# A change to a kernel

A Trainium2 kernel in raw Bass. Each change is traced through the code before it is run; then its result is given, and at the end why.

## The inputs

From the reference program:

~~~python
kernel_name = 'mk_gnn_preln_d1_gnn_r8_a548f8'
~~~

The reference program's inputs, by name, type and shape:

~~~text
x: float32 [6250, 256]
src: int32 [206250]
dst: int32 [206250]
edge_attr_32: float32 [206250, 32]
L0_gnn_W_n2m: float32 [128, 256]
L0_gnn_W_r2m: float32 [128, 32]
L0_gnn_Wl: float32 [128, 128]
L0_gnn_bl: float32 [128]
L0_gnn_Wr: float32 [128, 128]
L0_gnn_br: float32 [128]
L0_gnn_We: float32 [128, 128]
L0_gnn_att: float32 [8, 16]
L0_gnn_bias: float32 [128]
L0_gnn_W_m2n: float32 [256, 128]
~~~

## The kernel

This version passes the check below. Parts that the changes do not touch are left out, as marked.

~~~python
from contextlib import ExitStack
import numpy as np
import concourse.bass as bass
from concourse import mybir
FP32, BF16, I32 = mybir.dt.float32, mybir.dt.bfloat16, mybir.dt.int32
ALU, ACT, AX = mybir.AluOpType, mybir.ActivationFunctionType, mybir.AxisListType
P = 128
N, D_NODE, D_MSG, D_RBF, HEADS = 6250, 256, 128, 32, 8
D_HEAD = D_MSG // HEADS
E = 206250
TILES = 4
GROUP = TILES * P
SPLIT = 2
PIECE = GROUP // SPLIT
PT = TILES // SPLIT
PIECES = -(-E // PIECE)
OVERLAP = PIECES * PIECE - E
WINDOWS = -(-N // P)
LAST_ROWS = N - (WINDOWS - 1) * P
STEPS = -(-(PIECES + WINDOWS - 1) // SPLIT)
PARTS = 3
HC = D_HEAD + 2
MSG = HEADS * HC
CNT = MSG + 1
AGG = CNT + D_RBF
# ... lines 26 to 30 left out
SLOPE = 0.2
RING = 24
# ... lines 33 to 38 left out
WALK = SPLIT * MASK_ROWS
META_ROWS = WALK - (WINDOWS - 1)
CHUNKS = -(-MASK_ROWS // P)
LAG = BATCH + 9
ROWS = BATCH * HEADS
# ... lines 44 to 48 left out
XCHUNKS = 6
WRING = 4
FB = 7
FBATCH = WINDOWS // FB
# ... lines 53 to 62 left out
def inside(j, count):
    return not isinstance(j, int) or 0 <= j < count
def one(k):
    return slice(k, k + 1) if isinstance(k, int) else bass.DynSlice(k, 1)
def entries(nc, engine, tab, k, top):
    at_k = slice(SPLIT * k, SPLIT * k + SPLIT) if isinstance(k, int) else bass.DynSlice(SPLIT * k, SPLIT)
    _, values = nc.values_load_multi_w_load_instructions(
# ... lines 70 to 82 left out
def gat_kernel(nc, x, src, dst, edge_attr, W_n2m, W_r2m, Wl, bl, Wr, br, We, att, bias, W_m2n, out):
    xl_table = nc.dram_tensor("xl_table", (WINDOWS * P + 1, D_MSG), FP32, kind="Internal").ap()
# ... lines 85 to 87 left out
    with ExitStack() as ctx:
        def sb(name, shape, dt=FP32):
            return ctx.enter_context(nc.sbuf_tensor(name, shape, dt))
        xr_parts = sb("xr_parts", [P, WINDOWS, PARTS, D_MSG], BF16)
        ident = sb("ident", [P, P])
        ident16 = sb("ident16", [P, P], BF16)
# ... lines 94 to 100 left out
        W_outT = sb("W_outT", [P, D_NODE])
        bias_col = sb("bias_col", [P, 1])
        minus_slot = sb("minus_slot", [P, MASK_ROWS * TILES])
        src_tab = sb("src_tab", [P, MASK_ROWS * TILES], I32)
        win_tab = sb("win_tab", [1, WALK], I32)
        edge_tab = sb("edge_tab", [1, WALK], I32)
        banks = ctx.enter_context(nc.psum_tensor("banks", [P, 8, 512], FP32))
        prologue(nc, banks, xl_table, meta_dram, slot_dram, masks_dram,
                 (x, src, dst, W_n2m, W_r2m, Wl, bl, Wr, br, We, att, bias, W_m2n),
                 xr_parts, ident, ident16, ones, iota_n, node_of, att_bc, att_pad, Wc, Wc2, W_outT,
                 bias_col, minus_slot, src_tab, win_tab, edge_tab)
# ... lines 112 to 118 stand in the diff
             bias_col, minus_slot, src_tab, win_tab, edge_tab):
    x, src, dst, W_n2m, W_r2m, Wl, bl, Wr, br, We, att, bias, W_m2n = inputs
    full_w = WINDOWS - 1
    xc = full_w // XCHUNKS
    full_p = PIECES - 1
    real = PIECE - OVERLAP
    with ExitStack() as ctx:
        def sb(name, shape, dt=FP32):
            return ctx.enter_context(nc.sbuf_tensor(name, shape, dt))
        def sem(name):
            return ctx.enter_context(nc.semaphore(name))
        x_sb = sb("x_sb", [P, WINDOWS, D_NODE])
# ... lines 131 to 133 left out
        rows = sb("rows", [P, CHUNKS, SPLIT, 3, PIECE], I32)
        pads = rows[0:META_ROWS - PIECES, 0, 0]
# ... lines 136 to 179 left out
        x_in = [sem(f"x_in{i}") for i in range(XCHUNKS + 1)]
        masks_out = sem("masks_out")
        meta_out, far_out, slots_out, halo_in = map(sem, ("meta_out", "far_out", "slots_out", "halo_in"))
        lr_out = [sem(f"lr_out{i}") for i in range(WRING)]
        weights_in, lasts_in = map(sem, ("weights_in", "lasts_in"))
        rows_in = [sem(f"rows_in{i}") for i in range(CHUNKS)]
        ones_ready, ident_zero, ident_ready, iotas_int, iotas_ready, pads_ready, x_tail_zero, far_ready = map(
            sem, ("ones_ready", "ident_zero", "ident_ready", "iotas_int", "iotas_ready", "pads_ready",
                  "x_tail_zero", "far_ready"))
        root_ready, ident16_ready, wT_done, wT_ready, w_prod, w_copied = map(
            sem, ("root_ready", "ident16_ready", "wT_done", "wT_ready", "w_prod", "w_copied"))
        ends_set, runs_ready, starts_ready, firsts_ready, masks_ready = map(
            sem, ("ends_set", "runs_ready", "starts_ready", "firsts_ready", "masks_ready"))
        halo_set, head_set, pad_set, att_placed, w2_set, w2_ready = map(
            sem, ("halo_set", "head_set", "pad_set", "att_placed", "w2_set", "w2_ready"))
        lasts_ready, lasts_spread, counted, clipped, first_ready, begun_ready, walk_spread, walk_done, \
            tabs_ready = map(sem, ("lasts_ready", "lasts_spread", "counted", "clipped", "first_ready",
                                   "begun_ready", "walk_spread", "walk_done", "tabs_ready"))
        col_set, col_ready, base_ready, piece_ready, keys_ready, conv_ready, slots_ready, tab_done, tab_copied = map(
            sem, ("col_set", "col_ready", "base_ready", "piece_ready", "keys_ready", "conv_ready", "slots_ready",
                  "tab_done", "tab_copied"))
        bn_done, mv_done, var_done, std_done, rstd_done, shift_done = map(
            sem, ("bn_done", "mv_done", "var_done", "std_done", "rstd_done", "shift_done"))
        h_ready, hT_done, hT_ready, proj_done, lr_ready, hi_ready, rest_ready, mid_ready, lo_ready = map(
            sem, ("h_ready", "hT_done", "hT_ready", "proj_done", "lr_ready", "hi_ready", "rest_ready", "mid_ready",
                  "lo_ready"))
        ctx.callback(nc.all_engine_barrier, sems_to_clear=range(x_in[0].num, lo_ready.num + 1))
        block = ctx.enter_context(nc.Block())
# ... lines 208 to 219 left out
        def _(sp):
# ... lines 221 to 225 left out
            sp.dma_start(meta_dram[full_p, 1, 0:OVERLAP].rearrange("(k a) -> k a", a=1),
                         bass.AP(dst.tensor, E - real, [[0, OVERLAP], [1, 1]])).then_inc(meta_out, 16)
# ... lines 228 to 268 left out
        def _(pool):
            nc.gpsimd.memset(ones[:], 1.0).then_inc(ones_ready, 1)
            nc.gpsimd.memset(ident[:], 0.0).then_inc(ident_zero, 1)
            nc.gpsimd.memset(x_sb[:, full_w, :], 0.0).then_inc(x_tail_zero, 1)
            nc.gpsimd.memset(pads[:, 0], NO_ROW).then_inc(pads_ready, 1)
            nc.gpsimd.memset(pads[:, 1:3], NO_NODE).then_inc(pads_ready, 1)
            nc.gpsimd.memset(keys[:, :, 0:1], -float(NO_NODE)).then_inc(halo_set, 1)
            nc.gpsimd.memset(keys[:, :, GROUP + 1:GROUP + 2], -float(NO_NODE)).then_inc(halo_set, 1)
            nc.gpsimd.iota(iota_ni[:], pattern=[[1, P]], base=0, channel_multiplier=0).then_inc(iotas_int, 1)
            nc.gpsimd.iota(iota_si, pattern=[[1, WALK]], base=0, channel_multiplier=0).then_inc(iotas_int, 1)
            nc.gpsimd.iota(iota_wi[:], pattern=[[0, 1]], base=0, channel_multiplier=1).then_inc(iotas_int, 1)
            nc.gpsimd.iota(entry_ci[:], pattern=[[SPLIT * P, CHUNKS], [1, SPLIT]], base=0, channel_multiplier=SPLIT
                           ).then_inc(iotas_int, 1)
            nc.gpsimd.memset(of_head[:], 1.0).then_inc(head_set, 1)
            nc.gpsimd.memset(att_pad[:], 0.0).then_inc(pad_set, 1)
            pool.wait_ge(head_set, 1)
            nc.gpsimd.affine_select(out=of_head[:], in_=of_head[:], compare_op=ALU.is_ge, fill=0.0, base=0,
                                    pattern=[[-D_HEAD, HEADS]], channel_multiplier=1).then_inc(head_set, 1)
            pool.wait_ge(head_set, 2)
            nc.gpsimd.affine_select(out=of_head[:], in_=of_head[:], compare_op=ALU.is_ge, fill=0.0, base=D_HEAD - 1,
                                    pattern=[[D_HEAD, HEADS]], channel_multiplier=-1).then_inc(head_set, 1)
            pool.wait_ge(ident_zero, 1)
            nc.gpsimd.affine_select(out=ident[:], in_=ident[:], compare_op=ALU.not_equal, fill=1.0, base=0,
                                    pattern=[[-1, P]], channel_multiplier=1).then_inc(ident_ready, 1)
            pool.wait_ge(ident_ready, 1)
            nc.gpsimd.tensor_copy(ident16[:], ident[:]).then_inc(ident16_ready, 1)
            pool.wait_ge(piece_ready, 2)
            pool.wait_ge(meta_out, 16 * n_meta)
            for c, r in enumerate(chunk_rows):
                for q in range(SPLIT):
                    i = c * SPLIT + q
                    pool.indirect_dma_start(out=rows[0:r, c, q].rearrange("p i e -> p (i e)"), out_offset=None,
                                            in_=meta_dram.rearrange("g i e -> g (i e)"),
                                            in_offset=bass.IndirectOffsetOnAxis(ap=piece_col[0:r, i:i + 1], axis=0)
                                            ).then_inc(rows_in[c], 16)
            for w, s, r in sweep(pool, 0, WRING, WINDOWS - 2, WINDOWS + 2, WRING, WRING):
                if inside(w, WINDOWS):
                    pool.wait_ge(lr_ready, w + 1)
                    nc.gpsimd.tensor_copy(parts_of(xr_parts, w, 0), lr_sb[:, s, D_MSG:]).then_inc(hi_ready, 1)
                if inside(w - 1, WINDOWS):
                    pool.wait_ge(rest_ready, w)
                    nc.gpsimd.tensor_copy(parts_of(xr_parts, w - 1, 1), rest[:, (s - 1) % WRING]).then_inc(mid_ready, 1)
                if inside(w - 2, WINDOWS):
                    pool.wait_ge(mid_ready, w - 1)
                    nc.gpsimd.tensor_tensor(parts_of(xr_parts, w - 2, 2), rest[:, (s - 2) % WRING],
                                            parts_of(xr_parts, w - 2, 1), ALU.subtract).then_inc(lo_ready, 1)
        @block.scalar
        def _(act):
# ... lines 317 to 352 left out
            for w, s, _ in sweep(act, -2, WRING, WINDOWS - 2, WINDOWS, WRING, WRING):
                if inside(w + 2, WINDOWS):
                    if inside(w, WINDOWS):
                        act.wait_ge(hT_done, w + 1)
                    nc.scalar.activation(h[:, s % 2], at(x_sb, w + 2), ACT.Relu, bias=shift[:, one(w + 2)],
                                         scale=rstd[:, one(w + 2)]).then_inc(h_ready, 1)
# ... lines 359 to 365 left out
        def _(pe):
            pe.wait_ge(ones_ready, 1)
            pe.wait_ge(lasts_ready, 1)
            part = PIECES // 2
# ... lines 370 to 382 left out
            for c, r in enumerate(chunk_rows):
                for q in range(SPLIT):
                    i, e = c * SPLIT + q, c * P * SPLIT + q
                    mm = nc.tensor.matmul(col_ps[0:r, i:i + 1], begun[:, e:c * P * SPLIT + r * SPLIT:SPLIT],
# ... lines 387 to 399 left out
            for c, r in enumerate(chunk_rows):
# ... lines 401 to 403 left out
                for t in range(TILES):
                    i, q = divmod(t, SPLIT)
                    for n, of in enumerate((minus_rows, src_rows)):
                        mm = nc.tensor.transpose(tab_ps[c % 2 * 2 + n][:, t, 0:r],
# ... lines 408 to 429 left out
        def _(dve):
# ... lines 431 to 451 left out
            part = PIECES // 2
# ... lines 453 to 461 left out
            nc.vector.tensor_tensor(first_entry[:], first[:], node_of[0:WINDOWS], ALU.add).then_inc(first_ready, 1)
# ... lines 463 to 466 left out
            for ps, cols in col_parts:
                nc.vector.tensor_scalar(win_col[ps, cols], col_ps[ps, cols], -1.0, None, ALU.add).then_inc(col_ready, 1)
# ... lines 469 to 473 left out
            for i in (0, 1):
                nc.vector.tensor_scalar(walk[0:1, 0, i * WALK // 2:(i + 1) * WALK // 2], cps[i][0:1, 0:WALK // 2],
                                        -1.0, None, ALU.add).then_inc(walk_done, 1)
# ... lines 477 to 484 left out
            for c, r in enumerate(chunk_rows):
# ... lines 486 to 488 left out
                for q in range(SPLIT):
                    i, e = c * SPLIT + q, slice(q * PIECE, (q + 1) * PIECE)
                    nc.vector.tensor_scalar(keys[0:r, c, 1 + q * PIECE:1 + (q + 1) * PIECE], rows[0:r, c, q, 1],
                                            minus_base[0:r, i:i + 1], None, ALU.add).then_inc(keys_ready, 1)
                    nc.vector.tensor_scalar(minus_rows[0:r, c % 2, e], rows[0:r, c, q, 2], -1.0,
                                            plus_base[0:r, i:i + 1], ALU.mult, ALU.add).then_inc(conv_ready, 1)
# ... lines 495 to 516 left out
            nc.vector.tensor_scalar(var_eps[:], mv[:, :, 1], EPS, None, ALU.add).then_inc(var_done, 1)
# ... lines 518 to 529 left out
            nc.vector.tensor_scalar(far_row[:], far_sign[:], -FAR, None, ALU.add).then_inc(far_ready, 2)
# ... lines 531 to 535 left out
            for w in range(WINDOWS + 1):
                if w < WINDOWS:
# ... lines 538 to 541 left out
                    nc.vector.tensor_tensor(lr_sb[:, w % WRING], proj_ps[w % 2][:, 0:2 * D_MSG], lr_bias[:], ALU.add
                                            ).then_inc(lr_ready, 1)
                if w >= 1:
# ... lines 545 to 547 left out
                    nc.vector.tensor_tensor(rest[:, (w - 1) % WRING], lr_sb[:, (w - 1) % WRING, D_MSG:],
                                            xr_parts[:, w - 1, 0], ALU.subtract).then_inc(rest_ready, 1)
                if w in masks_made:
                    i = masks_made.index(w)
                    c, q = divmod(i, SPLIT)
                    r = chunk_rows[c]
                    if i == 0:
                        dve.wait_ge(halo_in, 16 * 6)
# ... lines 556 to 562 stand in the diff
        def sem(name):
            return ctx.enter_context(nc.semaphore(name))
        rbf = sb("rbf", [P, RING, TILES * D_RBF])
        slot_bc = sb("slot_bc", [P, SRING, GROUP], BF16)
        masks = sb("masks", [P, MRING, MASKS], BF16)
        xl_g = sb("xl_g", [P, RING, TILES, D_MSG])
# ... lines 569 to 572 left out
        distance = sb("distance", [P, TILES, P])
        onehot = sb("onehot", [P, 2, TILES, P])
        msg = sb("msg", [P, 2, TILES, AGG])
# ... lines 576 to 589 left out
        z_ps = [banks[:, h, 0:PIECE] for h in range(SPLIT)]
        rbfT_ps, LT_ps = banks[:, 2, 0:P], [banks[:, 3 + 3 * par, 0:PIECE] for par in (0, 1)]
        turned = banks[:, 4].rearrange("p (i c r) -> p i c r", i=2, c=PT)
        w_ps = banks[:, 4].rearrange("p (i t r) -> p i t r", i=2, t=TILES)[:, 0]
        wm_ps = banks[:, 4].rearrange("p (i t r) -> p t r i", i=2, t=TILES)
        U_ps = banks[:, 5, 0:AGG], banks[:, 2, P:P + AGG]
        ends_ps = banks[0:1, 7].rearrange("p (i r) -> p i r", i=4)
        ends_back, factor_ps = banks[:, 7, 0:2], banks[:, 7, 8:8 + HEADS]
        loads = [sem(f"loads{i}") for i in range(RING)]
        slots_in = [sem(f"slots_in{i}") for i in range(SRING)]
        gathers = [sem(f"gathers{i}") for i in range(RING)]
        masks_in = [sem(f"masks_in{i}") for i in range(MRING)]
        FULL, GATHERED = SPLIT * 16, TILES * 16
# ... lines 603 to 614 stand in the diff
        first, last_turn = -2, STEPS + LAG + 1
        looped = (4 * BATCH - 1, STEPS - 2)
        FORTH, BACK, ENDS, CHAIN, SPREAD, RAISE, TURN, SCALE, RESCALE = 1, 2, 3, 4, 5, 6, 7, 8, 9
        def batch_at(s, r, piece):
            return None if (s - piece) % BATCH else r * (UNROLL // BATCH) + (s - piece) // BATCH - 1
# ... lines 620 to 625 left out
        @block.sync
        def _(sp):
            for k, s, r in sweep(sp, 0, 4 * BATCH, STEPS, MASK_ROWS, UNROLL, UNROLL):
                if inside(k, STEPS):
                    if inside(k - RING, STEPS):
                        sp.wait_ge(attr_ready, TICK * (k - RING + 1))
                    for h, e in enumerate(entries(nc, mybir.EngineType.SP, edge_tab, k, E - PIECE)):
                        sp.dma_start(rbf[:, s % RING, h * PT * D_RBF:(h + 1) * PT * D_RBF],
                                     edge_attr[bass.DynSlice(e, PIECE), :].rearrange("(p i) k -> p (i k)", i=PT)
                                     ).then_inc(loads[s % RING], 16)
                    if inside(k - SRING, STEPS):
# ... lines 637 to 642 stand in the diff
                for h in range(SPLIT):
# ... lines 644 to 649 stand in the diff
                if k >= RING:
                    pool.wait_ge(msg_ready, TICK * (k - RING + 1))
                for t in range(TILES):
                    e = TILES * k + t
                    pool.indirect_dma_start(out=xl_g[:, k % RING, t], out_offset=None, in_=xl_table,
                                            in_offset=bass.IndirectOffsetOnAxis(ap=src_tab[:, e:e + 1], axis=0)
                                            ).then_inc(gathers[k % RING], 16)
        @block.tensor
        def _(pe):
            pe.wait_ge(set_up, SET_UP)
            for k, s, r in sweep(pe, first, *looped, last_turn, UNROLL, UNROLL):
                if inside(k, STEPS):
# ... lines 662 to 666 left out
                    for h in range(SPLIT):
                        for part in range(PARTS):
                            nc.tensor.matmul(z_ps[h], parts_of(xr_parts, w[h], part),
# ... lines 670 to 676 left out
                    for h in range(SPLIT):
                        for i in range(PT):
                            mm = nc.tensor.matmul(z_ps[h][:, i::PT], xl_g[:, s % RING, i * SPLIT + h], ident[:],
                                                  start=False, stop=i == PT - 1)
                        mm.then_inc(z_done, 2 + h)
                if inside(k + 1, STEPS):
# ... lines 683 to 688 left out
                    nc.tensor.transpose(rbfT_ps, rbf[:, n], ident[:]).then_inc(rbfT_done, 1)
                b = batch_at(s, r, ENDS)
                if has(b):
                    at_m = ((s - ENDS) // BATCH - 1) % MRING
                    pe.wait_ge(run_done, b + 1)
                    if inside(b - 1, BATCHES):
                        pe.wait_ge(factor_ready, b)
                    for i, column in enumerate((run_max[:, 0:1], run_max[:, PIECE - 1:PIECE], masks[:, at_m, 0:1],
                                                masks[:, at_m, LAST - 1:LAST])):
                        unit = ident if i < 2 else ident16
                        mm = nc.tensor.matmul(ends_ps[:, i], column,
                                              unit[:].rearrange("p (h k d) -> p d k h", h=SPLIT, k=BATCH),
                                              start=True, stop=True)
                    mm.then_inc(ends_done, 1)
                b = batch_at(s, r, SPREAD)
                if has(b):
                    pe.wait_ge(ends_listed, 2 * b + 2)
                    for i in (0, 1):
                        mm = nc.tensor.matmul(ends_back[:, i:i + 1], end_row[:, i], ones[0:1, 0:1],
                                              start=True, stop=True)
                    mm.then_inc(back_done, 1)
                if inside(k - 1, STEPS):
# ... lines 711 to 716 left out
                    for h in range(SPLIT):
                        mm = nc.tensor.matmul(LT_ps[par][h * ROWS:(h + 1) * ROWS],
                                              att_pad[:, ROWS - HEADS - i * HEADS:2 * ROWS - HEADS - i * HEADS],
                                              uT[:, n, h * PIECE:(h + 1) * PIECE], start=i == 0, stop=last)
                    mm.then_inc(L_done, 1)
                if inside(k - LAG, STEPS):
# ... lines 723 to 726 left out
                    for h in range(SPLIT):
# ... lines 728 to 731 left out
                        for i in range(PT):
                            t = i * SPLIT + h
                            mm = nc.tensor.matmul(U_ps[h], onehot[:, j % 2, t], msg[:, j % 2, t],
                                                  start=i == 0, stop=i == PT - 1)
                        mm.then_inc(agg_done, 1 + h)
                b = batch_at(s, r, TURN)
                if has(b):
                    pe.wait_ge(weight_ready, b + 1)
                    pe.wait_ge(last_ready, b + 1)
                    if inside(b - 1, BATCHES):
                        pe.wait_ge(msg_ready, TICK * BATCH * b)
                    for i in range(PT):
                        nc.tensor.transpose(turned[:, 0, i], low[:, i::PT], ident[:])
                        mm = nc.tensor.transpose(turned[:, 1, i], last_max[:, i::PT], ident[:])
                    mm.then_inc(wT_done, 1)
                    pe.wait_ge(shrink_ready, b + 1)
                    nc.tensor.matmul(factor_ps, ones[0:1, :], shrink[:], start=True, stop=True).then_inc(spread_done, 1)
        @block.scalar
        def _(act):
            for k, s, r in sweep(act, first, *looped, last_turn, UNROLL, UNROLL):
                b = batch_at(s, r, TURN)
                if has(b):
                    act.wait_ge(below_ready, b + 1)
                    nc.scalar.activation(low[:], low[:], ACT.Exp).then_inc(weight_ready, 1)
                b = batch_at(s, r, SCALE)
                if has(b):
                    act.wait_ge(spread_done, b + 1)
                    if inside(b - 1, BATCHES):
                        act.wait_ge(node_saved, 2 * b)
                        node = last_node[:, ((s - SCALE) // BATCH - 2) % 3]
                        nc.scalar.activation(factor[:], factor_ps, ACT.Identity, bias=node[:, 1:2], scale=node[:, 0:1]
                                             ).then_inc(factor_ready, 1)
# ... lines 764 to 766 left out
                if inside(k - LAG + 1, STEPS):
                    if inside(k - LAG, STEPS):
                        act.wait_ge(oh_ready, TICK * (k - LAG + 1))
                    for t in range(TILES):
                        nc.scalar.activation(distance[:, t], iota_n[:], ACT.Abs,
                                             bias=minus_slot[:, one(TILES * (k - LAG + 1) + t)]).then_inc(dist_ready, 1)
# ... lines 773 to 803 left out
        def _(dve):
# ... lines 805 to 809 left out
            for k, s, r in sweep(dve, first, *looped, last_turn, UNROLL, UNROLL):
                a = k - LAG - 1
                if isinstance(k, int) and 0 <= k < ACC_PARTS:
                    part = WINDOWS // ACC_PARTS
                    nc.vector.memset(acc[:, k * part:(k + 1) * part], 0.0).then_inc(acc_zero, 1)
                if inside(k + 2, STEPS):
                    n, q = (s + 2) % 4, (s + 2) % SRING
                    dve.wait_ge(slots_in[q], (r * (UNROLL // SRING) + (s + 2) // SRING + 1) * 16)
                    if inside(k - 2, STEPS):
                        dve.wait_ge(z_done, Z * (k - 1))
# ... lines 820 to 825 left out
                    if (s + 2) % BATCH == BATCH - 1:
                        b = r * (UNROLL // BATCH) + (s + 2) // BATCH
                        dve.wait_ge(ohT_ready, k + 3)
                        if inside(b - 3, BATCHES):
                            dve.wait_ge(factor_ready, b - 1)
# ... lines 831 to 836 left out
                if inside(a, STEPS):
                    if isinstance(a, int) and a == 0:
                        dve.wait_ge(acc_zero, ACC_PARTS)
                    if (s - LAG - 1) % BATCH == 0:
                        b = r * (UNROLL // BATCH) + (s - LAG - 1) // BATCH
                        if inside(b - 1, BATCHES):
                            dve.wait_ge(rescaled, b)
# ... lines 844 to 850 left out
                if inside(k - LAG + 1, STEPS):
                    row = slice(m % BATCH * HEADS, (m % BATCH + 1) * HEADS)
                    if m % BATCH == 0:
                        b = r * (UNROLL // BATCH) + (s - LAG + 1) // BATCH
                        dve.wait_ge(wT_done, b + 1)
# ... lines 856 to 880 left out
                if has(b):
                    at_m = ((s - BACK) // BATCH - 1) % MRING
                    dve.wait_ge(forth_done, b + 1)
                    nc.vector.tensor_tensor_scan(run_max[:, ::-1], masks[:, at_m, PIECE:0:-1], forth[:, ::-1], -BIG,
                                                 ALU.add, ALU.max).then_inc(run_done, 1)
                b = batch_at(s, r, CHAIN)
                if has(b):
                    par = (s - CHAIN) // BATCH % 2 ^ 1
                    found, old, new = by_head(seq_in[:]), by_head(seq_max[:, 1 - par]), by_head(seq_max[:, par])
                    nc.vector.tensor_copy(found[:, :, 0:1], old[:, :, SEQ - 1:SEQ]).then_inc(seq_ready, 1)
# ... lines 891 to 894 left out
                    nc.vector.tensor_tensor_scan(seq_max[:, par, ::-1], seq_cut[:, HEADS * SEQ:0:-1],
                                                 seq_forth[:, ::-1], -BIG, ALU.add, ALU.max).then_inc(seq_done, 1)
# ... lines 897 to 904 left out
                if has(b):
                    par, at_m = (s - RAISE) // BATCH % 2 ^ 1, ((s - RAISE) // BATCH - 1) % MRING
                    dve.wait_ge(ends_ready, b + 1)
                    nc.vector.scalar_tensor_tensor(out=forth[:], in0=masks[:, at_m, FIRST:FIRST + PIECE],
                                                   scalar=ends[:, 0:1], in1=run_max[:], op0=ALU.add, op1=ALU.max
                                                   ).then_inc(firsts_raised, 1)
                    dve.wait_ge(firsts_raised, b + 1)
                    nc.vector.scalar_tensor_tensor(out=run_max[:], in0=masks[:, at_m, LAST:LAST + PIECE],
                                                   scalar=ends[:, 1:2], in1=forth[:], op0=ALU.add, op1=ALU.max
# ... lines 914 to 916 left out
                    nc.vector.scalar_tensor_tensor(out=last_max[:], in0=masks[:, at_m, 1:MASK], scalar=-1.0 / BIG,
                                                   in1=run_max[:], op0=ALU.mult, op1=ALU.mult).then_inc(last_ready, 1)
                b = batch_at(s, r, RESCALE)
                if has(b) and inside(b - 1, BATCHES):
                    dve.wait_ge(factor_ready, b + 1)
                    dve.wait_ge(added, TICK * (a + 1))
                    last = acc[:, one(w_sum[SPLIT - 1]), 0:MSG].rearrange("p a (h c) -> p (a h) c", c=HC)
                    nc.vector.tensor_tensor(last, last, factor[:].unsqueeze(2).broadcast_to([P, HEADS, HC]), ALU.mult
                                            ).then_inc(rescaled, 1)
def finale(nc, banks, x, xl_table, xr_parts, ident, ident16, att_bc, Wc, W_outT, bias_col, acc, out):
    with ExitStack() as ctx:
        def sb(name, shape, dt=FP32):
# ... lines 929 to 940 stand in the diff
        z = sb("z_loop", [P, FB, D_MSG])
        relu_z = sb("relu_z", [P, FB, D_MSG])
        u = sb("u_loop", [P, FB, D_MSG])
        u_att = sb("u_att_loop", [P, FB, D_MSG])
        loop_logit = sb("loop_logit", [P, FB, HEADS])
        top = sb("top", [P, FB, HEADS])
        falls = sb("falls", [P, 2, FB, HEADS])
        weights = sb("weights", [P, 2, FB, HEADS])
        total_old = sb("total_old", [P, FB, HEADS])
        total = sb("total", [P, FB, HEADS])
        inv_total = sb("inv_total", [P, FB, HEADS])
        shares = sb("shares", [P, 2, FB, HEADS])
        old = sb("old", [P, 2, FB, D_MSG])
        own = sb("own", [P, 2, FB, D_MSG])
        gatT = sb("gatT", [P, FB, P])
# ... lines 956 to 996 stand in the diff
            nc.gpsimd.memset(Wc4[:], 0.0).then_inc(w4_set, 1)
            pool.wait_ge(w4_set, 1)
# ... lines 999 to 1071 stand in the diff
                return ap.rearrange("p w (h d) -> p w h d", h=HEADS)
            def spread(ap):
                return ap.unsqueeze(3).broadcast_to([P, FB, HEADS, D_HEAD])
            def of(b):
                return acc[:, b * FB:(b + 1) * FB]
# ... lines 1077 to 1095 stand in the diff
            nc.vector.reciprocal(inv_deg[:], deg[:]).then_inc(inv_done, 1)
# ... lines 1097 to 1102 stand in the diff
                in1=acc[:, :, 0:MSG].rearrange("p w (h c) -> p w h c", c=HC)[:, :, :, HC - 1], op0=ALU.mult, op1=ALU.add
                ).then_inc(node_max_done, 1)
            for b in range(-1, FBATCH):
                n = b + 1
                if b >= 0:
                    dve.wait_ge(weights_done, b + 1)
                    nc.vector.tensor_tensor(total_old[:], sums_of(b)[:, :, :, D_HEAD], weights[:, 0], ALU.mult
                                            ).then_inc(told_done, 1)
                    dve.wait_ge(told_done, b + 1)
                    nc.vector.tensor_tensor(total[:], total_old[:], weights[:, 1], ALU.add).then_inc(total_done, 1)
# ... lines 1113 to 1115 left out
                    nc.vector.tensor_tensor(shares[:], weights[:],
                                            inv_total[:].unsqueeze(1).broadcast_to([P, 2, FB, HEADS]), ALU.mult
                                            ).then_inc(shares_done, 1)
                    dve.wait_ge(shares_done, b + 1)
                    if b >= 2:
                        dve.wait_ge(gatT_done, b - 1)
                    nc.vector.tensor_tensor(heads(old[:, b % 2]), sums_of(b)[:, :, :, 0:D_HEAD], spread(shares[:, 0]),
                                            ALU.mult).then_inc(old_done, 1)
                    dve.wait_ge(xl_loaded[b % 2], (b // 2 + 1) * 16)
                    nc.vector.tensor_tensor(heads(own[:, b % 2]), heads(xl_in[:, b % 2]), spread(shares[:, 1]),
                                            ALU.mult).then_inc(own_done, 1)
                if n < FBATCH:
                    dve.wait_ge(z_done, n + 1)
                    dve.wait_ge(xl_loaded[n % 2], (n // 2 + 1) * 16)
# ... lines 1130 to 1139 stand in the diff
                                                   op0=ALU.mult, op1=ALU.add).then_inc(u_done, 1)
                    dve.wait_ge(u_done, n + 1)
                    nc.vector.tensor_tensor(u_att[:], u[:], att_bc[:].unsqueeze(1).broadcast_to([P, FB, D_MSG]),
                                            ALU.mult).then_inc(att_done, 1)
                    dve.wait_ge(att_done, n + 1)
                    nc.vector.tensor_reduce(loop_logit[:], heads(u_att[:]), AX.X, ALU.add).then_inc(logit_done, 1)
                    dve.wait_ge(logit_done, n + 1)
                    dve.wait_ge(node_max_done, 1)
                    nc.vector.tensor_tensor(top[:], loop_logit[:], node_max[:, n * FB:(n + 1) * FB], ALU.max).then_inc(top_done, 1)
                    dve.wait_ge(top_done, n + 1)
# ... lines 1150 to 1156 stand in the diff
    import concourse.bacc as bacc
    from concourse.bass_utils import run_bass_kernel_spmd as run
    nc = bacc.Bacc("TRN2", target_bir_lowering=False, num_devices=1)
    arrays, args = {}, []
    for name in _INS:
        a = np.ascontiguousarray(inputs[name])
        arrays[f"in_{name}"] = a
        args.append(nc.dram_tensor(f"in_{name}", a.shape, mybir.dt.from_np(a.dtype), kind="ExternalInput").ap())
    args.append(nc.dram_tensor("out_0", (N, D_NODE), FP32, kind="ExternalOutput").ap())
    gat_kernel(nc, *args)
    return run(nc, [arrays], core_ids=[0]).results[0]["out_0"]
~~~

## The check

Each version is built for the chip and then run in the instruction-level simulator with its race detector on. The run must end, and the outputs must be finite and agree with the reference within bounds. A version can fail by a data race, a semaphore race, a deadlock, NaN or inf, wrong values, a read of memory that it has not written, or a refusal by the build. The simulator fills memory that was never written with NaN and refuses most reads of bytes that still belong to an earlier tile.

## Change 1, to the kernel above

~~~diff
--- before.py
+++ after.py
@@ -112,7 +112,7 @@
         acc = sb("acc", [P, WINDOWS, AGG])
         edge_loop(nc, banks, xl_table, slot_dram, masks_dram, edge_attr,
                   xr_parts, ident, ident16, ones, iota_n, node_of, att_pad, Wc2, minus_slot, src_tab, win_tab,
-                  edge_tab, acc)
+                  edge_tab, acc, x, out)
         finale(nc, banks, x, xl_table, xr_parts, ident, ident16, att_bc, Wc, W_outT, bias_col, acc, out)
 def prologue(nc, banks, xl_table, meta_dram, slot_dram, masks_dram, inputs,
              xr_parts, ident, ident16, ones, iota_n, node_of, att_bc, att_pad, Wc, Wc2, W_outT,
@@ -556,7 +556,7 @@
                     masks_of(masks_b[0:r, c, q], keys[0:r, c, q * PIECE:(q + 1) * PIECE + 2], i + 1)
 def edge_loop(nc, banks, xl_table, slot_dram, masks_dram, edge_attr,
               xr_parts, ident, ident16, ones, iota_n, node_of, att_pad, Wc2, minus_slot, src_tab, win_tab, edge_tab,
-              acc):
+              acc, x, out):
     with ExitStack() as ctx:
         def sb(name, shape, dt=FP32):
             return ctx.enter_context(nc.sbuf_tensor(name, shape, dt))
@@ -603,12 +603,14 @@
         (set_up, acc_zero, ohT_ready, node_saved, rbfT_done, rbfT_ready, z_done, relu_ready, u_ready, L_done, dist_ready, oh_ready,
          attr_ready, msg_ready, agg_done, added, forth_done, run_done, ends_done, seq_ready, seq_half, seq_done,
          ends_listed, fall_ready, shrink_ready, back_done, ends_ready, firsts_raised, run_ready, below_ready,
-         last_ready, weight_ready, wT_done, spread_done, factor_ready, rescaled) = map(sem, (
+         last_ready, weight_ready, wT_done, spread_done, factor_ready, rescaled, x_set) = map(sem, (
              "set_up", "acc_zero", "ohT_ready", "node_saved", "rbfT_done", "rbfT_ready", "z_done", "relu_ready", "u_ready", "L_done",
              "dist_ready", "oh_ready", "attr_ready", "msg_ready", "agg_done", "added", "forth_done", "run_done",
              "ends_done", "seq_ready", "seq_half", "seq_done", "ends_listed", "fall_ready", "shrink_ready",
              "back_done", "ends_ready", "firsts_raised", "run_ready", "below_ready", "last_ready", "weight_ready",
-             "wT_done", "spread_done", "factor_ready", "rescaled"))
+             "wT_done", "spread_done", "factor_ready", "rescaled", "x_set"))
+        XPARTS = 16
+        XPART = (FBATCH - 1) * FB * P // XPARTS
         block = ctx.enter_context(nc.Block())
         SET_UP, ACC_PARTS = 4, 7
         TICK, Z = 3, 5
@@ -637,6 +639,9 @@
                         sp.wait_ge(ohT_ready, k - SRING + 1)
                     sp.dma_start(slot_bc[:, s % SRING], slot_dram[one(k)].broadcast_to([P, GROUP])
                                  ).then_inc(slots_in[s % SRING], 16)
+                if s in (32, 44) and inside(r, XPARTS // 2):
+                    some = bass.DynSlice((2 * r + s // 44) * XPART, XPART)
+                    sp.dma_start(out[some, :], x[some, :]).then_inc(x_set, 16)
                 b, at_m = r * (UNROLL // BATCH) + s // BATCH, s // BATCH % MRING
                 if s % BATCH == 0 and inside(b - MRING, BATCHES):
                     sp.wait_ge(last_ready, b - MRING + 1)
@@ -644,6 +649,7 @@
                     at_row = h * ROWS + s % BATCH * HEADS
                     sp.dma_start(masks[at_row:at_row + HEADS, at_m],
                                  masks_dram[one(SPLIT * k + h)].broadcast_to([HEADS, MASKS])).then_inc(masks_in[at_m], 16)
+            sp.wait_ge(x_set, 16 * XPARTS)
         @block.gpsimd
         def _(pool):
             for k in range(STEPS):
@@ -929,12 +935,12 @@
             return ctx.enter_context(nc.sbuf_tensor(name, shape, dt))
         def sem(name):
             return ctx.enter_context(nc.semaphore(name))
-        x_in = sb("x_in", [P, 2, FB, D_NODE])
+        x_in = sb("x_in", [P, FB, D_NODE])
         xl_in = sb("xl_in", [P, 2, FB, D_MSG])
         deg = sb("deg", [P, WINDOWS])
         inv_deg = sb("inv_deg", [P, WINDOWS])
-        mean = sb("mean", [P, 2 * TILES, D_RBF])
-        meanT = sb("meanT", [P, 2, P])
+        mean = sb("mean", [P, 2, 2 * TILES, D_RBF])
+        meanT = sb("meanT", [P, 2, 2, P])
         Wc4 = sb("Wc4", [P, TILES, D_MSG])
         missing = sb("missing", [P, WINDOWS])
         node_max = sb("node_max", [P, WINDOWS, HEADS])
@@ -956,41 +962,37 @@
         result = sb("result", [P, 2, FB, D_NODE])
         (deg_done, missing_done, inv_done, node_max_done, mean_done, meanT_done, meanT_ready, z_done, z_added, relu_done,
          u_done, att_done, logit_done, top_done, falls_done, weights_done, told_done, total_done, itotal_done,
-         shares_done, old_done, own_done, gatT_done, gatT_ready, y_done, result_ready, tail_loaded, mean_zero, w4_set, w4_ready) = map(sem, (
+         shares_done, old_done, own_done, gatT_done, gatT_ready, y_done, result_ready, tail_loaded, mean_zero, w4_set, w4_ready, x_loaded) = map(sem, (
              "deg_done", "missing_done", "inv_done", "node_max_done", "mean_done", "meanT_done", "meanT_ready",
              "zl_done", "z_added", "relul_done", "ul_done", "attl_done", "logitl_done", "top_done", "falls_done", "weights_done",
              "told_done", "total_done", "itotal_done", "shares_done", "old_done", "own_done", "gatT_done",
-             "gatT_ready", "y_done", "result_ready", "tail_loaded", "mean_zero", "w4_set", "w4_ready"))
-        xl_loaded, x_loaded = ([sem(f"{name}_loaded{i}") for i in (0, 1)] for name in ("xl", "x"))
+             "gatT_ready", "y_done", "result_ready", "tail_loaded", "mean_zero", "w4_set", "w4_ready", "x_loaded"))
+        xl_loaded = [sem(f"xl_loaded{i}") for i in (0, 1)]
         written = [sem(f"written{i}") for i in (0, 1)]
         block = ctx.enter_context(nc.Block())
         T_ps = banks[:, 0:2].rearrange("p b (w d) -> p (b w) d", d=P)
         z_ps = banks[:, 2:4].rearrange("p b (w d) -> p (b w) d", d=D_MSG)
         y_ps = banks[:, 4:8].rearrange("p b (w d) -> p (b w) d", d=D_NODE)
+        meanT_ps = banks[:, 7, D_NODE:].rearrange("p (i r) -> p i r", i=2)
         halves = ((0, 4), (4, FB))
+        LAST_B = FBATCH - 1
         @block.sync
         def _(sp):
             def rows(table, b, n=FB):
                 return table[b * (FB * P):b * (FB * P) + n * P, :].rearrange("(w p) d -> p w d", p=P)
-            def load_x(b):
-                whole = FB if b < FBATCH - 1 else FB - 1
-                sp.dma_start(x_in[:, b % 2, 0:whole], rows(x, b, whole)).then_inc(x_loaded[b % 2], 16)
-                if b == FBATCH - 1:
-                    sp.dma_start(x_in[0:LAST_ROWS, b % 2, FB - 1], x[N - LAST_ROWS:N, :]).then_inc(tail_loaded, 16)
             for b in (0, 1):
                 sp.dma_start(xl_in[:, b], rows(xl_table, b)).then_inc(xl_loaded[b], 16)
-            for b in range(FBATCH):
-                whole = FB if b < FBATCH - 1 else FB - 1
-                sp.dma_start(rows(out, b, whole), rows(x, b, whole)).then_inc(x_loaded[0], 16)
-            sp.dma_start(out[N - LAST_ROWS:N, :], x[N - LAST_ROWS:N, :]).then_inc(x_loaded[0], 16)
-            for b in range(-1, FBATCH):
-                if b + 3 < FBATCH:
-                    sp.wait_ge(own_done, b + 2)
-                    sp.dma_start(xl_in[:, (b + 1) % 2], rows(xl_table, b + 3)).then_inc(xl_loaded[(b + 1) % 2], 16)
-                if b < 0:
-                    continue
+            sp.dma_start(x_in[:, 0:FB - 1], rows(x, LAST_B, FB - 1)).then_inc(x_loaded, 16)
+            sp.dma_start(x_in[0:LAST_ROWS, FB - 1], x[N - LAST_ROWS:N, :]).then_inc(tail_loaded, 16)
+            for b in range(2, FBATCH):
+                sp.wait_ge(own_done, b - 1)
+                sp.dma_start(xl_in[:, b % 2], rows(xl_table, b)).then_inc(xl_loaded[b % 2], 16)
+            sp.wait_ge(result_ready, 2 * FBATCH)
+            sp.dma_start(rows(out, LAST_B, FB - 1), result[:, LAST_B % 2, 0:FB - 1]).then_inc(written[LAST_B % 2], 16)
+            sp.dma_start(out[N - LAST_ROWS:N, :], result[0:LAST_ROWS, LAST_B % 2, FB - 1]
+                         ).then_inc(written[LAST_B % 2], 16)
             for i in (0, 1):
-                sp.wait_ge(written[i], 16 * (len(range(i, FBATCH, 2)) + (i == (FBATCH - 1) % 2)))
+                sp.wait_ge(written[i], 16 * (len(range(i, FBATCH, 2)) + (i == LAST_B % 2)))
         @block.gpsimd
         def _(pool):
             nc.gpsimd.memset(mean[:], 0.0).then_inc(mean_zero, 1)
@@ -999,73 +1001,101 @@
             for t in range(TILES):
                 q = slice(t * D_RBF, (t + 1) * D_RBF)
                 nc.gpsimd.tensor_copy(Wc4[q, t], Wc[q, :]).then_inc(w4_ready, 1)
-            pool.wait_ge(x_loaded[0], 16 * (FBATCH + 1))
-            for b in range(FBATCH):
+            for b in range(LAST_B):
                 pool.wait_ge(result_ready, 2 * (b + 1))
-                whole = FB if b < FBATCH - 1 else FB - 1
-                dst = out[b * (FB * P):b * (FB * P) + whole * P, :].rearrange("(w p) d -> p w d", p=P)
-                pool.dma_start(dst, result[:, b % 2, 0:whole], accum_op=ALU.add).then_inc(written[b % 2], 16)
-            pool.dma_start(out[N - LAST_ROWS:N, :], result[0:LAST_ROWS, (FBATCH - 1) % 2, FB - 1], accum_op=ALU.add
-                           ).then_inc(written[(FBATCH - 1) % 2], 16)
+                pool.dma_start(out[b * (FB * P):(b + 1) * (FB * P), :].rearrange("(w p) d -> p w d", p=P),
+                               result[:, b % 2], accum_op=ALU.add).then_inc(written[b % 2], 16)
         @block.tensor
         def _(pe):
-            for b in range(-1, FBATCH):
+            def turn_means(n):
+                pe.wait_ge(mean_done, n + 1)
+                if n:
+                    pe.wait_ge(meanT_ready, n)
+                if n >= 3:
+                    pe.wait_ge(result_ready, 2 * (n - 2))
+                for i in (0, 1):
+                    four = mean[:, n % 2, i * TILES:(i + 1) * TILES].rearrange("p w k -> p (w k)")
+                    mm = nc.tensor.transpose(meanT_ps[:, i], four, ident[:])
+                mm.then_inc(meanT_done, 1)
+            def add_parts(n):
+                if n:
+                    pe.wait_ge(z_added, n)
+                for lo, hi in halves:
+                    for part in range(PARTS):
+                        nc.tensor.matmul(z_ps[:, lo:hi], ident16[:], xr_parts[:, n * FB + lo:n * FB + hi, part],
+                                         start=part == 0, stop=False)
+            def add_means(n):
+                pe.wait_ge(meanT_ready, n + 1)
+                for i, (lo, hi) in enumerate(halves):
+                    mm = nc.tensor.matmul(z_ps[:, lo:hi], meanT[:, n % 2, i], Wc4[:, 0:hi - lo], start=False, stop=True)
+                mm.then_inc(z_done, 1)
+            turn_means(0)
+            add_parts(0)
+            pe.wait_ge(w4_ready, TILES)
+            add_means(0)
+            turn_means(1)
+            add_parts(1)
+            add_means(1)
+            for b in range(FBATCH):
+                pe.wait_ge(old_done, b + 1)
+                pe.wait_ge(own_done, b + 1)
+                if b:
+                    pe.wait_ge(gatT_ready, b)
+                for i in range(FB):
+                    nc.tensor.matmul(T_ps[:, i], old[:, b % 2, i], ident[:], start=True, stop=False)
+                    mm = nc.tensor.matmul(T_ps[:, i], own[:, b % 2, i], ident[:], start=False, stop=True)
+                mm.then_inc(gatT_done, 1)
+                if b + 2 < FBATCH:
+                    turn_means(b + 2)
+                    add_parts(b + 2)
+                pe.wait_ge(gatT_ready, b + 1)
+                for half, (lo, hi) in enumerate(halves):
+                    if b:
+                        pe.wait_ge(result_ready, 2 * b - 1 + half)
+                    if half:
+                        pe.wait_ge(meanT_ready, min(b + 3, FBATCH))
+                    for i in range(lo, hi):
+                        mm = nc.tensor.matmul(y_ps[:, i], gatT[:, i], W_outT[:], start=True, stop=True)
+                    mm.then_inc(y_done, 1)
+                if b + 2 < FBATCH:
+                    add_means(b + 2)
+        @block.scalar
+        def _(act):
+            def copy_means(n):
+                act.wait_ge(meanT_done, n + 1)
+                if n >= 2:
+                    act.wait_ge(z_done, n - 1)
+                nc.scalar.activation(meanT[:, n % 2], meanT_ps, ACT.Copy).then_inc(meanT_ready, 1)
+            def relu_of(n):
+                act.wait_ge(z_added, n + 1)
+                if n:
+                    act.wait_ge(u_done, n)
+                nc.scalar.activation(relu_z[:], z[:], ACT.Relu, scale=1.0 - SLOPE).then_inc(relu_done, 1)
+            def weights_of(n):
+                act.wait_ge(falls_done, 2 * n + 2)
+                nc.scalar.activation(weights[:], falls[:], ACT.Exp).then_inc(weights_done, 1)
+            copy_means(0)
+            relu_of(0)
+            copy_means(1)
+            weights_of(0)
+            for b in range(FBATCH):
                 n = b + 1
                 if n < FBATCH:
-                    pe.wait_ge(mean_done, n + 1)
-                    if b >= 1:
-                        pe.wait_ge(gatT_ready, b)
-                    for i in (0, 1):
-                        four = mean[:, i * TILES:(i + 1) * TILES].rearrange("p w k -> p (w k)")
-                        mm = nc.tensor.transpose(T_ps[:, i], four, ident[:])
-                    mm.then_inc(meanT_done, 1)
-                    if n:
-                        pe.wait_ge(z_added, n)
-                    for lo, hi in halves:
-                        for part in range(PARTS):
-                            nc.tensor.matmul(z_ps[:, lo:hi], ident16[:], xr_parts[:, n * FB + lo:n * FB + hi, part],
-                                             start=part == 0, stop=False)
-                    if n == 0:
-                        pe.wait_ge(w4_ready, TILES)
-                    pe.wait_ge(meanT_ready, n + 1)
-                    for i, (lo, hi) in enumerate(halves):
-                        mm = nc.tensor.matmul(z_ps[:, lo:hi], meanT[:, i], Wc4[:, 0:hi - lo], start=False, stop=True)
-                    mm.then_inc(z_done, 1)
-                if b >= 0:
-                    pe.wait_ge(old_done, b + 1)
-                    pe.wait_ge(own_done, b + 1)
-                    pe.wait_ge(meanT_ready, min(n + 1, FBATCH))
-                    for i in range(FB):
-                        nc.tensor.matmul(T_ps[:, i], old[:, b % 2, i], ident[:], start=True, stop=False)
-                        mm = nc.tensor.matmul(T_ps[:, i], own[:, b % 2, i], ident[:], start=False, stop=True)
-                    mm.then_inc(gatT_done, 1)
-                    pe.wait_ge(gatT_ready, b + 1)
+                    relu_of(n)
+                act.wait_ge(gatT_done, b + 1)
+                if b:
+                    act.wait_ge(y_done, 2 * b)
+                nc.scalar.activation(gatT[:], T_ps[:, 0:FB], ACT.Identity, bias=bias_col[:]).then_inc(gatT_ready, 1)
+                if b + 2 < FBATCH:
+                    copy_means(b + 2)
+                if n < FBATCH:
+                    weights_of(n)
+                if b < LAST_B:
+                    if b >= 2:
+                        act.wait_ge(written[b % 2], (b // 2) * 16)
                     for half, (lo, hi) in enumerate(halves):
-                        if b:
-                            pe.wait_ge(result_ready, 2 * b - 1 + half)
-                        for i in range(lo, hi):
-                            mm = nc.tensor.matmul(y_ps[:, i], gatT[:, i], W_outT[:], start=True, stop=True)
-                        mm.then_inc(y_done, 1)
-        @block.scalar
-        def _(act):
-            for b in range(-1, FBATCH):
-                n = b + 1
-                if n < FBATCH:
-                    act.wait_ge(meanT_done, n + 1)
-                    nc.scalar.activation(meanT[:], T_ps[:, 0:2], ACT.Copy).then_inc(meanT_ready, 1)
-                if n < FBATCH:
-                    act.wait_ge(z_added, n + 1)
-                    if n:
-                        act.wait_ge(u_done, n)
-                    nc.scalar.activation(relu_z[:], z[:], ACT.Relu, scale=1.0 - SLOPE).then_inc(relu_done, 1)
-                if b >= 0:
-                    act.wait_ge(gatT_done, b + 1)
-                    if b:
-                        act.wait_ge(y_done, 2 * b)
-                    nc.scalar.activation(gatT[:], T_ps[:, 0:FB], ACT.Identity, bias=bias_col[:]).then_inc(gatT_ready, 1)
-                if n < FBATCH:
-                    act.wait_ge(falls_done, 2 * n + 2)
-                    nc.scalar.activation(weights[:], falls[:], ACT.Exp).then_inc(weights_done, 1)
+                        act.wait_ge(y_done, 2 * b + half + 1)
+                        nc.scalar.activation(result[:, b % 2, lo:hi], y_ps[:, lo:hi], ACT.Copy).then_inc(result_ready, 1)
         @block.vector
         def _(dve):
             def heads(ap):
@@ -1077,19 +1107,12 @@
             def sums_of(b):
                 return of(b)[:, :, 0:MSG].rearrange("p w (h c) -> p w h c", c=HC)
             def means(n):
-                if n:
-                    dve.wait_ge(meanT_done, n)
+                if n >= 2:
+                    dve.wait_ge(meanT_done, n - 1)
                 nc.vector.tensor_tensor(
-                    mean[:, 0:FB], of(n)[:, :, CNT:AGG],
+                    mean[:, n % 2, 0:FB], of(n)[:, :, CNT:AGG],
                     inv_deg[:, n * FB:(n + 1) * FB].unsqueeze(2).broadcast_to([P, FB, D_RBF]), ALU.mult
                     ).then_inc(mean_done, 1)
-            def results(b):
-                for half, (lo, hi) in enumerate(halves):
-                    dve.wait_ge(y_done, 2 * b + half + 1)
-                    if half == 0:
-                        if b >= 2:
-                            dve.wait_ge(written[b % 2], (b // 2) * 16)
-                    nc.vector.tensor_copy(result[:, b % 2, lo:hi], y_ps[:, lo:hi]).then_inc(result_ready, 1)
             nc.vector.tensor_scalar(deg[:], acc[:, :, MSG], 1.0, None, ALU.max).then_inc(deg_done, 1)
             nc.vector.tensor_scalar(missing[:], acc[:, :, MSG], 1.0, -1.0, ALU.min, ALU.add).then_inc(missing_done, 1)
             dve.wait_ge(deg_done, 1)
@@ -1097,6 +1120,7 @@
             dve.wait_ge(inv_done, 1)
             dve.wait_ge(mean_zero, 1)
             means(0)
+            means(1)
             dve.wait_ge(missing_done, 1)
             nc.vector.scalar_tensor_tensor(
                 out=node_max[:], in0=missing[:].unsqueeze(2).broadcast_to([P, WINDOWS, HEADS]), scalar=BIG,
@@ -1130,10 +1154,8 @@
                     if n:
                         dve.wait_ge(u_done, n)
                     nc.vector.tensor_tensor(z[:], z_ps[:, 0:FB], xl_in[:, n % 2], ALU.add).then_inc(z_added, 1)
-                if n + 1 < FBATCH:
+                if n >= 1 and n + 1 < FBATCH:
                     means(n + 1)
-                if b >= 1:
-                    results(b - 1)
                 if n < FBATCH:
                     dve.wait_ge(relu_done, n + 1)
                     nc.vector.scalar_tensor_tensor(out=u[:], in0=z[:], scalar=SLOPE, in1=relu_z[:],
@@ -1150,7 +1172,13 @@
                     nc.vector.tensor_tensor(falls[:, 0], node_max[:, n * FB:(n + 1) * FB], top[:], ALU.subtract
                                             ).then_inc(falls_done, 1)
                     nc.vector.tensor_tensor(falls[:, 1], loop_logit[:], top[:], ALU.subtract).then_inc(falls_done, 1)
-            results(FBATCH - 1)
+            dve.wait_ge(x_loaded, 16)
+            dve.wait_ge(tail_loaded, 16)
+            dve.wait_ge(written[LAST_B % 2], (LAST_B // 2) * 16)
+            for half, (lo, hi) in enumerate(halves):
+                dve.wait_ge(y_done, 2 * LAST_B + half + 1)
+                nc.vector.tensor_tensor(result[:, LAST_B % 2, lo:hi], y_ps[:, lo:hi], x_in[:, lo:hi], ALU.add
+                                        ).then_inc(result_ready, 1)
 _INS = ["x", "src", "dst", "edge_attr_32"] + ["L0_gnn_" + n for n in (
     "W_n2m", "W_r2m", "Wl", "bl", "Wr", "br", "We", "att", "bias", "W_m2n")]
 def kernel(**inputs):
~~~

### Trace

1. Hunks in order.
 - `edge_loop` gains `x, out`, and the call matches.
 - Semaphore `x_set`, `XPARTS = 16` and `XPART` are added.
 - SP in the edge loop issues DRAM copies `out[some] <- x[some]`, then waits `x_set` for 256.
 - In `finale`, `x_in` loses its two buffers, `mean` and `meanT` gain two, and `x_loaded` becomes one semaphore.
 - `meanT_ps` is new, in bank 7 columns 256..511.
 - SP loads `x_in` for the last batch only and stores that batch's result plainly. Pool accumulates batches 0..5.
 - PE and ACT are reordered into a two-ahead pipeline. ACT evacuates results 0..5.
 - DVE does `means(0)` and `means(1)` early, and adds `x_in` for batch 6.

2. Sizes: WINDOWS 49, FBATCH 7, PIECES 806, STEPS 427, LAST_ROWS 106. XPART = 6*7*128/16 = 336, so 16 parts cover rows 0..5375. Batch 6 covers 5376..6143 by `rows(out, LAST_B, FB - 1)`, plus 106 tail rows. The cover is exact, with no overlap.

3. Are exactly 16 copies issued? `sweep` and UNROLL are in left-out lines. With UNROLL 48 and the loop starting at 4*BATCH = 32 (BATCH 8 fits two groups of 64 rows in 128 partitions), there are (427-32)//48 = 8 trips, with r = 0..7 at s = 32 and 44. Indices 2r + s//44 give 0,1 .. 14,15. In the remainder r = 8 is an int and `inside(8, 8)` is false. That gives 16*16 = 256, which `sp.wait_ge(x_set, 16 * XPARTS)` awaits. Only the total is awaited, so partial counts cannot mislead. The printed numbers fit this reading.

4. Does Pool's accumulate meet a copy in flight? The copies end before SP leaves the edge block, and `finale` is a later block. Batch 6 is no longer accumulated, so its plain store has no partner.

5. `mean`: `means(n)` for n >= 2 waits `meanT_done >= n - 1`, the transposes of n-2, which used the same half. n = 2 waits 1 and n = 6 waits 5. The loop call runs for n = 1..5 and makes means 2..6, so all seven exist. Slot 7 is zeroed by `memset(mean[:])`. `meanT`: `copy_means(n)` waits `z_done >= n - 1`, the readers of n-2. Both close.

6. Bank 7 is shared by y slot 6 (columns 0..255) and `meanT_ps`. Can PE and ACT meet there?
 - `turn_means(n)` waits `meanT_ready >= n`, so the previous copy has finished.
 - For n >= 3 it also waits `result_ready >= 2(n-2)`, so y of batch n-3 is read. It runs in iteration b = n-2, where the newest y is n-3.
 - y half 1 waits `meanT_ready >= min(b+3, 7)`, so `copy_means(b+2)` has left the bank, and `result_ready >= 2b`.
 - Half 0 uses banks 4 and 5 only.
 No collision on these orders. A transpose clearing the bank's bits is harmless, since each y matmul is a complete group.

7. Bits in banks 2 and 3: `add_parts(n)` starts each bank once and `add_means(n)` adds with `start=False`. Between them PE writes only banks 4..7. `z_added >= n` protects the reader.

8. `result_ready` is now incremented by ACT (12) and DVE (2). Could DVE's first increment satisfy PE's wait for 12 while ACT still reads batch 5 half 1? DVE needs `y_done >= 13`. PE issues those matmuls after `gatT_ready >= 7`, whose producer on ACT follows both results of batch 5. The Trainium skill's PSUM page calls ScalarE's queue strict FIFO, so ACT's twelfth increment comes first. Pool's waits go up to 12 and are met by ACT only. SP awaits 14.

9. `written[0]`: Pool gives 16 for each of batches 0, 2, 4, and SP gives 32 after `result_ready >= 14`. DVE has by then passed `written[0] >= 48`. The final waits are 80 and 48. ACT at b = 2 awaits 16 and at b = 4 awaits 32, with one transfer in flight each time.

10. Deadlock walk.
 - Start: DVE makes means 0 and 1; PE turns 0; ACT copies 0; z(0); `relu_of(0)`; PE turns 1; ACT copies 1; `weights_of(0)`.
 - b = 3: DVE n = 4 needs `weights_done` 4, issued by ACT in iteration 2. It then makes old(3), own(3), z(4) and means(5), needing `meanT_done` 4 from PE iteration 1.
 - PE then turns 5 after `result_ready` 6, ACT's iteration 2.
 - ACT: relu(4), gatT(3), copy 5, weights(4), results(3).
 - b = 6: no turn, y waits `meanT_ready` 7, reached in iteration 4.
 The order advances.

11. New operands of DVE's last add: `y_ps[:, lo:hi]` is one PSUM input, `x_in[:, lo:hi]` is SBUF, the output is SBUF fp32. That is legal. SBUF use in `finale` falls by 7168 bytes and rises by 2048.

12. Who writes `x_in` before that add? `sp.dma_start(x_in[:, 0:FB - 1], ...)` fills slots 0..5 on all partitions. `sp.dma_start(x_in[0:LAST_ROWS, FB - 1], ...)` fills slot 6 on partitions 0..105. DVE's second half reads `x_in[:, 4:7]` on all 128 partitions. Is there a memset for partitions 106..127 of slot 6? Pool clears `mean` and `Wc4` only, and the new ACT and DVE lines write nothing there. A two-slot buffer loaded every batch would have left older x rows in those bytes. This buffer is loaded once, so nothing under the name `x_in` writes 22 partitions * 1024 bytes.

13. Do those bytes reach the output? The tail store takes `result[0:LAST_ROWS, ...]`, so the values are discarded. The read itself still happens, on every schedule. The address most likely lay under an edge-loop tensor such as `rbf`, so the bytes may be finite leftovers of another tensor. They are still either never written or another tile's data.

14. Weighing. Orders, banks and counts close. The one certain defect is the read of `x_in` slot 6, partitions 106..127, by the last `tensor_tensor` before any write. The stored output is unaffected, which leaves some room for a pass if leftover bytes are tolerated. The forecast is a refused read.

Verdict before the run: it reads memory that it has not written, or goes out of bounds (chance of passing: 42 in 100).

### Result

The version read memory that it had not written, or went out of bounds.

~~~text
RuntimeError: Attempt to read data for sbuf tensor x_in (id: 93) accessed memory that's potentially conflicting with
  - rbf (line 562, 
~~~

## Trying a fix

Step 12 found this fault. The message's `x_in` is the tensor read by DVE's last add, and its bytes in slot 6, partitions 106 to 127, still count as `rbf`, declared at line 562 in `edge_loop`. The message is cut after that entry.

~~~diff
--- before.py
+++ after.py
@@ -984,4 +984,5 @@
                 sp.dma_start(xl_in[:, b], rows(xl_table, b)).then_inc(xl_loaded[b], 16)
             sp.dma_start(x_in[:, 0:FB - 1], rows(x, LAST_B, FB - 1)).then_inc(x_loaded, 16)
+            sp.wait_ge(mean_zero, 2)
             sp.dma_start(x_in[0:LAST_ROWS, FB - 1], x[N - LAST_ROWS:N, :]).then_inc(tail_loaded, 16)
             for b in range(2, FBATCH):
@@ -997,4 +998,5 @@
         def _(pool):
             nc.gpsimd.memset(mean[:], 0.0).then_inc(mean_zero, 1)
+            nc.gpsimd.memset(x_in[:, FB - 1], 0.0).then_inc(mean_zero, 1)
             nc.gpsimd.memset(Wc4[:], 0.0).then_inc(w4_set, 1)
             pool.wait_ge(w4_set, 1)
@@ -1119,5 +1121,5 @@
             nc.vector.reciprocal(inv_deg[:], deg[:]).then_inc(inv_done, 1)
             dve.wait_ge(inv_done, 1)
-            dve.wait_ge(mean_zero, 1)
+            dve.wait_ge(mean_zero, 2)
             means(0)
             means(1)
~~~

Pool clears all 128 partitions of slot 6, SP loads the 106 tail rows only after that, and DVE waits for both increments, so every byte of the last add is written in order. `mean_zero` ends at 2 and both waits take 2. Pool waits for nothing before the memsets, so no cycle forms, and no space is added. The remaining risk is a fault that the refused read hid, such as a count in left-out `sweep`. Chance of passing: 88 in 100.

The patched version stopped with an error in the simulator.

~~~text
RuntimeError: Attempt to update semaphore #126 written0 but it's being used by a software dma
~~~

### A second try, on top of the first

The run shows the refused read of `x_in` gone; a second fault that it hid now shows. The message names `written0`, semaphore 126. In `finale`, Pool's accumulating stores of batches 0, 2 and 4 increment `written[0]`; a DMA from Pool is a software DMA. After `result_ready` reaches 14, SP adds 16 twice more to `written[LAST_B % 2]`, and 6 % 2 is 0, so two hardware DMAs update that semaphore. The simulator refuses this mix, although the count of 80 closes. The change set it off by moving batch 6's two stores to SP. The repair has to count SP's stores on a semaphore no Pool DMA uses. `x_loaded` serves: only SP's DMAs increment it, and DVE's wait for 16 precedes its last adds, hence `result_ready` 14. The other printed semaphores of DMAs in `finale` have one issuer each.

~~~diff
--- before.py
+++ after.py
@@ -990,9 +990,10 @@
                 sp.dma_start(xl_in[:, b % 2], rows(xl_table, b)).then_inc(xl_loaded[b % 2], 16)
             sp.wait_ge(result_ready, 2 * FBATCH)
-            sp.dma_start(rows(out, LAST_B, FB - 1), result[:, LAST_B % 2, 0:FB - 1]).then_inc(written[LAST_B % 2], 16)
+            sp.dma_start(rows(out, LAST_B, FB - 1), result[:, LAST_B % 2, 0:FB - 1]).then_inc(x_loaded, 16)
             sp.dma_start(out[N - LAST_ROWS:N, :], result[0:LAST_ROWS, LAST_B % 2, FB - 1]
-                         ).then_inc(written[LAST_B % 2], 16)
+                         ).then_inc(x_loaded, 16)
+            sp.wait_ge(x_loaded, 48)
             for i in (0, 1):
-                sp.wait_ge(written[i], 16 * (len(range(i, FBATCH, 2)) + (i == LAST_B % 2)))
+                sp.wait_ge(written[i], 16 * len(range(i, LAST_B, 2)))
         @block.gpsimd
         def _(pool):
~~~

`written` now belongs to Pool's DMAs alone and ends at 48 in both entries, for batches 0, 2, 4 and 1, 3, 5. `x_loaded` takes 16 from the load and 32 from the two stores, so the wait for 48 covers all three. Its late increments follow DVE's wait for 16 through `result_ready`, so they cannot race with it. No semaphore is added. The remaining risk is a value or race fault that only the end of the run shows. Chance of passing: 90 in 100.

The patched version passed the check.

The passing run confirms the split of the semaphores, and shows no refusal of `x_in`; the patched version was not run on a chip. The patches remove both faults that the check reports and keep the change. The memset changes no stored row, so it serves the check alone, and the runs do not show what a chip does when SP's and Pool's DMAs share a semaphore. The first adds a little more order than needed: `dve.wait_ge(mean_zero, 2)` also holds `means(0)` for the clearing of `x_in`. "declared at line 562" is wrong: that line is the `return` in `edge_loop`'s `sb`, through which `rbf` is allocated.

## Why change 1 failed

Two rules of the check decide. It refuses most reads of bytes that another tensor last held, even where the result is discarded. And the simulator refuses an update of a semaphore in use by Pool's software DMAs when it comes from SP's DMA, even where the total closes; the second run is the source of that rule. Before the change no printed line read `x_in`, and Pool alone counted on `written`.

On a chip the leftover values would pass only into partitions 106 to 127 of `result`, and the tail store takes `result[0:LAST_ROWS, ...]`. The Vector page calls each partition lane an independent pipeline, so no stored row changes: only the checker objects. A chip run was not run.

The trace in hindsight. Steps 12 and 13 decided the first fault. Step 14's doubt, that leftover bytes might be "tolerated", is settled: they are refused. Step 9 counted SP's 32 on `written[0]` correctly but did not ask which kind of DMA issues them, so it missed the second fault. So step 14's "The one certain defect" is false: the mixed semaphore was a second one. Step 3 rested on left-out lines, the body of `sweep` and UNROLL, and said so. Step 12's two-slot buffer loaded every batch is not the kernel before the change: there `load_x` is defined but no printed line calls it, and Pool accumulated into `out`.

To carry over. When a change starts reading a partly loaded tail tile on all 128 partitions, check who writes the partitions past the last row, since the check refuses most reads of bytes left by a freed tensor even if the result there is discarded. When it moves a store from Pool to SP, give the store a semaphore that Pool's DMAs do not use.
